# A change to a kernel

A Trainium2 kernel in Tile for eight cores. Each change is traced through the code before it is run; then its result is given, and at the end why.

## The inputs

From the reference program:

~~~python
kernel_name = 'mk_prb_d1_jaxref_r4_0970cb'
_drawn_inputs = setup_float32
def setup_float32(seed: int=0):
    np.random.seed(seed)
    _w = jnp.asarray
    def _L0_attn_setup():
        import jax, jax.numpy as jnp
        import numpy as np
        B, L, D = (2, 512, 256)
        H, HD = (16, 64)
        LD = 64
        key = jax.random.key(0)
        ks = jax.random.split(key, 6)
        s = lambda fan_in: 1.0 / np.sqrt(fan_in)
        x_bld = jax.random.normal(ks[0], (B, L, D), dtype=jnp.float32)
        Wq = jax.random.normal(ks[1], (D, H, HD), dtype=jnp.float32) * s(D)
        Wkv_down = jax.random.normal(ks[2], (D, LD), dtype=jnp.float32) * s(D)
        Wk_up = jax.random.normal(ks[3], (LD, H, HD), dtype=jnp.float32) * s(LD)
        Wv_up = jax.random.normal(ks[4], (LD, H, HD), dtype=jnp.float32) * s(LD)
        Wout = jax.random.normal(ks[5], (H, HD, D), dtype=jnp.float32) * s(H * HD)
        return {'x_bld': x_bld, 'Wq': Wq, 'Wkv_down': Wkv_down, 'Wk_up': Wk_up, 'Wv_up': Wv_up, 'Wout': Wout}
    _L0_attn_in = _L0_attn_setup()
    def _L0_ffn_setup():
        import jax, jax.numpy as jnp
        import numpy as np
        D_MODEL = 256
        key = jax.random.key(0)
        k_x, k_w, k_a1, k_a2 = jax.random.split(key, 4)
        x = jax.random.normal(k_x, (4, 512, D_MODEL), dtype=jnp.float32)
        weight = jax.random.normal(k_w, (D_MODEL, D_MODEL), dtype=jnp.float32) * 0.02
        aux_weight1 = jax.random.normal(k_a1, (D_MODEL, D_MODEL), dtype=jnp.float32) * 0.02
        aux_weight2 = jax.random.normal(k_a2, (D_MODEL, D_MODEL), dtype=jnp.float32) * 0.02
        bias = jnp.zeros((D_MODEL,), dtype=jnp.float32)
        return {'x': x, 'weight': weight, 'aux_weight1': aux_weight1, 'aux_weight2': aux_weight2, 'bias': bias}
    _L0_ffn_in = _L0_ffn_setup()
    _d = {'L0_attn_x_bld': _L0_attn_in['x_bld'], 'L0_attn_Wq': _L0_attn_in['Wq'], 'L0_attn_Wkv_down': _L0_attn_in['Wkv_down'], 'L0_attn_Wk_up': _L0_attn_in['Wk_up'], 'L0_attn_Wv_up': _L0_attn_in['Wv_up'], 'L0_attn_Wout': _L0_attn_in['Wout'], 'L0_ffn_weight': _L0_ffn_in['weight'], 'L0_ffn_aux_weight1': _L0_ffn_in['aux_weight1'], 'L0_ffn_aux_weight2': _L0_ffn_in['aux_weight2'], 'L0_ffn_bias': _L0_ffn_in['bias']}
    _x0 = _d['L0_attn_x_bld']
    _d['L0_attn_x_bld'] = jax.random.normal(jax.random.fold_in(jax.random.key(0), 1), (8, 1024, 256), dtype=_x0.dtype)
    del _x0
    return _d
def setup_float32(seed=0):
    import zlib
    import numpy as np
    out = dict(_drawn_inputs(seed))
    spreads = {'L0_ffn_bias': (0.0, 0.1)}
    factors = {}
    for name, (base, spread) in spreads.items():
        noise = np.random.default_rng([zlib.crc32(name.encode()), seed]).standard_normal(out[name].shape)
        drawn = base * np.exp(spread * noise) if base else spread * noise
        out[name] = jnp.asarray(drawn.astype(out[name].dtype))
    for name, factor in factors.items():
        out[name] = (out[name] * factor).astype(out[name].dtype)
    return out
def setup_inputs():
    return {k: jnp.asarray(v).astype(jnp.bfloat16) for k, v in setup_float32(0).items()}
~~~

## The kernel

This version passes the check below.

~~~python
import random
from contextlib import ExitStack
import concourse.tile as tile
from concourse import bass, mybir
from concourse.libnrt import PhysicalAddress
from concourse.replica_groups import get_dma_mask_from_physical, logical_to_physical_core_id
BF = mybir.dt.bfloat16
F32 = mybir.dt.float32
ACT = mybir.ActivationFunctionType
ALU = mybir.AluOpType
ET = mybir.EngineType
AX = mybir.AxisListType
NC = 4
ORDER = (3, 2, 1, 0)
LAST = ORDER[-1]
R_LO, R_HI = 1e-30, 1e18
NPT = 12
PRIO = (0.084, 0.061, 0.112, 0.088, 0.174, 0, 0.05, -9.0, 3, 2, (0.08, -2.14, 2.85, 1.97), (3, 2, 1), (788878, 366429, 341678, 247364, 142917, 286795, 587786, 433975, 706888, 122797, 999927, 61645, 369650, 177922))
def input_shard_spec():
    all8 = ("core_a", "core_b", "hbm")
    return {
        "L0_attn_x_bld": (all8, None, None),
        "L0_attn_Wv_up": (None, all8, None),
        "L0_attn_Wout": (all8, None, None),
        "L0_ffn_weight": (all8, None),
    }
def kernel(tc, ins, outs):
    nc = tc.nc
    x = ins["L0_attn_x_bld"]
    out = outs[0]
    msgs = [[2 * c, 2 * c + 1] for c in ORDER[:-1]] + [[2 * LAST], [2 * LAST + 1]]
    with tc.sbuf_pool(name="const", bufs=1) as cp:
        recv = [cp.tile([128, 8, 256 * len(m) + (8 if m is msgs[-1] else 0)], BF, name=f"recv{i}")
                for i, m in enumerate(msgs)]
        recvx = cp.tile([128, 8, 2048], BF, name="recvx")
        every = cp.tile([128, 8, 320], BF, name="every")
        flags = recv[NC][:, :, 256:264]
        nc.gpsimd.memset(flags, 1.0)
        with (
            tc.sbuf_pool(name="pp", bufs=NPT) as pp,
            tc.psum_pool(name="ps", bufs=1) as sps,
            tc.psum_pool(name="po", bufs=1) as ops,
            tc.psum_pool(name="pm", bufs=1) as mps,
            tc.collective(replica_groups=[list(range(8))], shared_outs=[r[:] for r in recv] + [recvx[:], every[:]],
                          sems=NC + 3) as cc,
            tc.manual_schedule(engines={ET.PE, ET.Activation, ET.DVE, ET.Pool}),
        ):
            t = body(tc, nc, cc, ins, x, out, recv, recvx, every, cp, pp, sps, ops, mps)
        guard(tc, nc, cp, out, recv[NC], recvx, t)
def guard(tc, nc, cp, out, last, recvx, t):
    lim = cp.tile([128, 4], F32, name="lim")
    bad = cp.tile([128, 1], F32, name="bad")
    one = cp.tile([128, 1], F32, name="one")
    cnt = cp.tile([1, 1], mybir.dt.int32, name="cnt")
    f = last[:, :, 256:264]
    nc.vector.memset(one[:], 1.0)
    nc.vector.tensor_reduce(out=lim[:, 0:1], in_=f[:, :, 0:4], axis=AX.XY, op=ALU.min)
    nc.vector.tensor_reduce(out=lim[:, 1:2], in_=f[:, :, 4:8], axis=AX.XY, op=ALU.max)
    nc.vector.tensor_scalar(out=lim[:, 2:3], in0=lim[:, 0:1], scalar1=R_LO, scalar2=None, op0=ALU.is_ge)
    nc.vector.scalar_tensor_tensor(out=bad[:], in0=lim[:, 1:2], scalar=R_HI, in1=lim[:, 2:3], op0=ALU.is_le, op1=ALU.mult)
    with tc.psum_pool(name="pg", bufs=1) as gps:
        pc = gps.tile([1, 1], F32, name="pc")
        nc.tensor.matmul(pc[:], lhsT=bad[:], rhs=one[:], start=True, stop=True)
        nc.vector.tensor_copy(out=cnt[:], in_=pc[:])
    good = nc.values_load(cnt[0:1, 0:1], skip_runtime_bounds_check_because="only compared, never an address")
    with tc.If(good < 128):
        exact(tc, nc, out, recvx, t)
def exact(tc, nc, out, recvx, t):
    ident, wqk, wvo, wd_sb, wf, bias_sb = t["ident"], t["wqk"], t["every"], t["wd_sb"], t["wf"], t["bias_sb"]
    latT, lat_aug = t["latT"], t["lat_aug"]
    with (
        tc.sbuf_pool(name="fb", bufs=1) as fp,
        tc.psum_pool(name="fs", bufs=1) as fs,
        tc.psum_pool(name="fm", bufs=1) as fm,
    ):
        nc.vector.tensor_copy(out=recvx[:, 0, :], in_=t["x_sb"][:].rearrange("p a b -> p (a b)"))
        allow = fp.tile([128, 2048], BF, name="allow")
        nc.gpsimd.memset(allow[:], 3.0e38)
        nc.gpsimd.affine_select(out=allow[:], in_=allow[:], pattern=[[-1, 2048]], compare_op=ALU.is_ge, fill=-3.0e38,
                                base=1024, channel_multiplier=1)
        xw = fp.tile([128, 8, 256], BF, name="xw")
        xt = fp.tile([128, 1, 256], BF, name="fxt")
        xn = fp.tile([128, 256], BF, name="fxn")
        xT = fp.tile([128, 2, 128], BF, name="fxT")
        xa = fp.tile([128, 2, 1024], BF, name="fxa")
        st = fp.tile([128, 6], F32, name="fst")
        mv = fp.tile([128, 2], F32, name="fmv")
        rs = fp.tile([128, 1], F32, name="frs")
        yacc = fp.tile([128, 8, 256], F32, name="yacc")
        wj = fp.tile([128, 2, 1, 128], BF, name="wj")
        wvj = fp.tile([128, 1, 256], BF, name="wvj")
        qj = fp.tile([128, 1024], BF, name="qj")
        qs = fp.tile([128, 128], BF, name="fqs")
        ss = fp.tile([128, 1024], F32, name="ss")
        nm = fp.tile([128, 1], F32, name="nm")
        p = fp.tile([128, 1024], BF, name="fp")
        pT = fp.tile([128, 8, 128], BF, name="fpT")
        r = fp.tile([128, 1], F32, name="fr")
        on = fp.tile([128, 128], BF, name="fon")
        oT = fp.tile([128, 128], BF, name="foT")
        hb = fp.tile([128, 1, 256], F32, name="fhb")
        with tc.For_i(0, 8, 1) as b:
            nc.vector.tensor_copy(out=xw[:].rearrange("p a b -> p (a b)"), in_=recvx[:, bass.ds(b, 1), :])
            with tc.For_i(0, 8, 1) as i:
                tok = bass.ds(i * 128, 128)
                nc.vector.tensor_copy(out=xt[:], in_=xw[:, bass.ds(i, 1), :])
                nc.vector.bn_stats(out=st[:], in_=xt[:, 0, :])
                nc.vector.bn_aggr(out=mv[:], in_=st[:])
                nc.gpsimd.tensor_scalar_add(rs[:], mv[:, 1:2], 1e-5)
                nc.gpsimd.tensor_tensor(out=rs[:], in0=rs[:], in1=t["nhalf"][:, 0:1], op=ALU.pow)
                nc.vector.tensor_scalar(out=xn[:], in0=xt[:, 0, :], scalar1=mv[:, 0:1], scalar2=rs[:], op0=ALU.subtract,
                                        op1=ALU.mult)
                pt = fm.tile([128, 2, 128], BF, name="t")
                for c in range(2):
                    nc.tensor.transpose(pt[:, c, :], xn[:, c * 128:(c + 1) * 128], ident[:])
                nc.vector.tensor_copy(out=xT[:], in_=pt[:])
                nc.vector.tensor_copy(out=xa[:, :, tok], in_=xT[:])
                pl = fm.tile([128, 448], F32, name="m")
                for c in range(2):
                    nc.tensor.matmul(pl[:, 0:128], lhsT=wd_sb[:, c].rearrange("p a l -> p (a l)"), rhs=xT[:, c, :],
                                     start=(c == 0), stop=(c == 1))
                for c in range(2):
                    nc.tensor.matmul(pl[:, 128:192], lhsT=xT[:, c, :], rhs=wd_sb[:, c, 0, :], start=(c == 0), stop=(c == 1))
                for c in range(2):
                    nc.tensor.matmul(pl[:, 192:448], lhsT=xT[:, c, :], rhs=wf[:, c, :], start=(c == 0), stop=(c == 1))
                nc.vector.tensor_copy(out=latT[:, tok], in_=pl[:, 0:128])
                nc.vector.tensor_copy(out=lat_aug[:, bass.ds(i, 1), 0:64], in_=pl[:, None, 128:192])
                nc.vector.tensor_add(hb[:, 0, :], pl[:, 192:448], bias_sb[:])
                nc.scalar.activation(out=hb[:], in_=hb[:], func=ACT.Tanh)
                nc.vector.tensor_add(yacc[:, bass.ds(i, 1), :], hb[:], xt[:])
            with tc.For_i(0, 8, 1) as j:
                nc.vector.tensor_copy(out=wj[:], in_=wqk[:, :, bass.ds(j, 1), :])
                nc.vector.tensor_copy(out=wvj[:], in_=wvo[:, bass.ds(j, 1), 0:256])
                for i in range(2):
                    pl = fs.tile([128, 1024], F32, name="sp")
                    for c in range(2):
                        nc.tensor.matmul(pl[:, 0:512], lhsT=wj[:, c, 0, :], rhs=xa[:, c, i * 512:(i + 1) * 512],
                                         start=(c == 0), stop=(c == 1))
                    nc.vector.tensor_copy(out=qj[:, i * 512:(i + 1) * 512], in_=pl[:, 0:512])
                with tc.For_i(0, 8, 1) as qt:
                    nc.vector.tensor_copy(out=qs[:], in_=qj[:, bass.ds(qt * 128, 128)])
                    for s in range(2):
                        h = slice(s * 64, s * 64 + 64)
                        sp = fs.tile([128, 1024], F32, name="sp")
                        for k in range(2):
                            nc.tensor.matmul(sp[:, k * 512:(k + 1) * 512], lhsT=qs[h, :], rhs=latT[h, k * 512:(k + 1) * 512],
                                             start=True, stop=True)
                        nc.scalar.activation(out=ss[:], in_=sp[:], func=ACT.Copy, scale=0.125)
                        nc.vector.tensor_tensor(out=ss[:], in0=ss[:], in1=allow[:, bass.ds(1024 - qt * 128, 1024)],
                                                op=ALU.min)
                        nc.vector.tensor_reduce(out=nm[:], in_=ss[:], axis=AX.X, op=ALU.max, negate=True)
                        nc.scalar.activation(out=p[:], in_=ss[:], func=ACT.Exp, bias=nm[:])
                        pt = fm.tile([128, 8, 128], BF, name="t")
                        for kb in range(8):
                            nc.tensor.transpose(pt[:, kb, :], p[:, kb * 128:(kb + 1) * 128], ident[:])
                        nc.vector.tensor_copy(out=pT[:], in_=pt[:])
                        po = fm.tile([128, 65], F32, name="o")
                        for kb in range(8):
                            nc.tensor.matmul(po[:], lhsT=pT[:, kb, :], rhs=lat_aug[:, kb, :], start=(kb == 0), stop=(kb == 7))
                        nc.vector.reciprocal(out=r[:], in_=po[:, 64:65])
                        nc.vector.tensor_scalar_mul(on[:, h], po[:, 0:64], r[:])
                    pt = fm.tile([128, 128], BF, name="t")
                    nc.tensor.transpose(pt[:], on[:], ident[:])
                    nc.vector.tensor_copy(out=oT[:], in_=pt[:])
                    pl = fm.tile([128, 1, 256], F32, name="m")
                    nc.tensor.matmul(pl[:, 0, :], lhsT=oT[:], rhs=wvj[:, 0, :], start=True, stop=True)
                    yq = yacc[:, bass.ds(qt, 1), :]
                    nc.vector.tensor_add(yq, pl[:], yq)
            nc.vector.tensor_copy(out=xw[:], in_=yacc[:])
            nc.sync.dma_start(out=out[bass.ds(b, 1)].rearrange("b (t p) d -> p (b t) d", p=128), in_=xw[:])
def filler_list(start, nb, dl_shift):
    COL = 0.000513
    fs = []
    phase = [0]
    def F(name, cols, deps, evs, outs=None, flex=False):
        fs.append(dict(name=name, cost=cols * COL, deps=deps, evs=evs, outs=outs or [name], ph=phase[0], flex=flex))
    def q(c, j):
        F(("q", c, j), 1024, [("xn", c)] + ([("wqk", j // 2)] if j else []), [("D", 0.6)], [("q", c, j), ("q", c, j + 1)], True)
    def y(c, qb):
        F(("y", c, qb), 2048, [("every",), ("xf", c)] + [("oT", c, j) for j in range(8)], [("D", 0.335)])
    def lat(i):
        F(("lat", i), 768, [("xn", i)], [("D", 0.331), ("D", 0.2)])
    def xn(i):
        F(("xn", i), 512, [("n", i)], [("D", 0.331)], None, True)
    def wqt(jj):
        F(("wqt", jj), 512, [], [("D", 0.331)], None, True)
    def wqk(jj):
        F(("wqk", jj), 512, [("wqt", jj)], [("D", 0.598)], None, True)
    def ffn(i):
        F(("ffn", i), 1024, [("wf",), ("xn", i)], [("D", 0.598)])
    o = ORDER
    lat(0)
    wqt(1)
    xn(1)
    wqk(1)
    F(("n", 2), 0, [("st", 2)], [("D", 0.52)])
    lat(1)
    q(o[0], 2)
    xn(2)
    lat(2)
    for jj in (2, 3):
        wqt(jj)
        wqk(jj)
        q(o[0], 2 * jj)
    for f in fs:
        f["early"] = True
    F(("kvt",), 64, [("wo",)], [("D", 0.26)])
    F(("wvo",), 256, [("kvt",)], [("D", 0.335)])
    F(("w1t",), 64, [("w1",)], [("D", 0.1)])
    F(("w12",), 128, [("w1t",)], [("D", 0.13)])
    F(("wft",), 128, [("w12",)], [("D", 0.13)])
    F(("wf",), 512, [("wfT",)], [("D", 0.331)])
    for j in (0, 2, 4, 6):
        q(o[1], j)
    phase[0] = 1
    ffn(o[0])
    q(o[2], 0)
    y(o[0], 0)
    q(o[2], 2)
    y(o[0], 1)
    q(o[2], 4)
    q(o[2], 6)
    ffn(o[1])
    ffn(o[2])
    phase[0] = 2
    q(o[3], 0)
    y(o[1], 0)
    q(o[3], 2)
    y(o[1], 1)
    q(o[3], 4)
    ffn(o[3])
    q(o[3], 6)
    phase[0] = 3
    y(o[2], 0)
    y(o[2], 1)
    c1, c2, c3 = (start[c] for c in o[1:])
    for ph, (b0, b1) in enumerate([(1, c1 - 1), (c1, c2 - 2), (c2, c3 - 1), (c3, nb - 2)]):
        part = [f for f in fs if f["ph"] == ph]
        tot, acc = sum(f["cost"] for f in part), 0.0
        for f in part:
            acc += f["cost"]
            f["dl"] = b0 + (b1 - b0) * acc / tot + dl_shift[ph]
    return fs
def make_plan(prm):
    b_s, b_pv, b_pvx, b_t, b_f, pen, amp, wait3, look, n_pv, dl_shift, wide, seeds = prm
    G = []
    for c in ORDER:
        for j in range(8):
            G += [(c, j, g) for g in [c] + list(range(c))]
    n0 = ORDER[0] + 1
    G[:2 * n0] = [G[i + k * n0] for i in range(n0) for k in range(2)]
    nb = len(G) // 2
    start = {c: min(i for i, g in enumerate(G) if g[0] == c) // 2 for c in ORDER}
    X2PE, PE2X, SW = 0.16, 0.20, 0.217
    T = {"pe": 7.45, "A": 7.7, "D": 9.14, "Pool": 9.72}
    rdy = {("q", ORDER[0], 0): 7.43, ("q", ORDER[0], 1): 7.7, ("lat", 3): 7.3, ("xn", 3): 5.9, ("xn", 0): 8.09,
           ("n", 1): 9.14, ("st", 2): 9.72, ("wo",): 9.0, ("w1",): 9.5}
    free = {"o": 8.09, "m": 7.76, 0: 6.0, 1: 7.7, 2: 7.43}
    fillers = filler_list(start, nb, dl_shift)
    plan = []
    def run_evs(pe_end, evs, outs):
        t = pe_end
        for e, us in evs:
            T[e] = max(T[e], pe_end + PE2X) + us
            t = max(t, T[e])
        for o in outs:
            rdy[o] = t
        return t
    pvq, nextS, gi = [], 0, 0
    trq, yq = [], []
    hbq = list(ORDER)
    sendq = [(k, ORDER[k]) for k in range(NC - 1)]
    recvq = []
    held, seen, closed, nrm = {}, {}, set(), {}
    sent_x = [0]
    cast = [0.0]
    last_send = [0.0]
    def housekeeping():
        if hbq:
            i = hbq[0]
            if ("ffn", i) in rdy and rdy["ffn", i] + 0.3 <= T["A"]:
                hbq.pop(0)
                plan.append(("ffn_b", i))
                T["A"] += 0.52
                T["Pool"] = max(T["Pool"], T["A"] + 0.18) + 1.1
                rdy["xf", i] = T["Pool"]
        if sendq:
            k, c = sendq[0]
            if all(("y", c, qb) in rdy and rdy["y", c, qb] + 0.3 <= T["pe"] for qb in range(2)):
                sendq.pop(0)
                plan.append(("send", k, c))
                last_send[0] = T["pe"]
                recvq.append((T["pe"] + 4.5, k, c))
        if ("wft",) in rdy and ("wvo",) in rdy and cast[0] == 0 and max(rdy["wft",], rdy["wvo",]) <= T["pe"]:
            cast[0] = T["pe"] + 9.5
            plan.append(("share",))
        if 0 < cast[0] <= T["pe"] and ("every",) not in rdy:
            plan.append(("shared",))
            rdy["every",] = T["pe"] + 0.3
            T["Pool"] = max(T["Pool"], T["pe"]) + 1.2
            rdy["wfT",] = T["Pool"]
        if nextS >= 8 and sent_x[0] == 0:
            sent_x[0] = 1
            plan.append(("send_x",))
        if nextS >= start[ORDER[2]] and sent_x[0] == 1:
            sent_x[0] = 2
            plan.append(("receive_x",))
        if recvq and recvq[0][0] <= T["pe"]:
            _, k, c = recvq.pop(0)
            plan.append(("receive", k, c))
    step = 0
    while gi < len(G) or pvq or trq or yq or fillers:
        if step % 16 == 0:
            rng = random.Random(seeds[min(step // 16, len(seeds) - 1)])
        step += 1
        housekeeping()
        pe = T["pe"]
        cand = []
        def add(key, order, st, kind, arg):
            cand.append((key + rng.gauss(0.0, amp), order, len(cand), st, kind, arg))
        early = any(f.get("early") for f in fillers)
        if gi < len(G) and len(pvq) < NPT - 1:
            gs = G[gi:gi + 2]
            need = [("q", g[0], g[1]) for g in gs] + [("lat", g[2]) for g in gs]
            slots = [0, 1, 2] if gs[0][0] in wide and not early and "p" not in free else [0, 1]
            slots = sorted(slots, key=lambda n: free[n])[:2]
            if all(n in rdy for n in need):
                st = max([pe + SW / 2] + [rdy[n] + X2PE for n in need]
                         + [free[slots[0]] + X2PE, free[slots[1]] + X2PE - 0.262])
                add(st - SW / 2 - b_s, 0, st, "S", slots)
        if "p" not in free and gi < len(G) and G[gi][0] not in wide:
            plan.append(("split",))
            free["p"] = free["q"] = free[2]
        gen = [n for n in "omqp" if n in free and (n != "p" or not (gi >= len(G) or G[gi][0] == LAST))]
        if early:
            gen.append(2)
        bk = min(gen, key=lambda n: free[n])
        bt = free[bk] + X2PE
        if pvq:
            g, ready = pvq[0]
            cj = g[:2]
            st = max(pe, ready + X2PE, bt if cj not in seen else 0)
            if (cj in seen or len(seen) == len(closed)) and ("lat", 2) in rdy:
                add(st - (b_pvx if len(pvq) > n_pv else b_pv), 1, st, "PV", None)
        if trq and trq[0][0] == LAST:
            c, j = trq[0]
            st = max(pe, rdy["on", c, j] + X2PE, bt)
            add(st - 0.3, 2, st, "T1", None)
        elif len(trq) > 1:
            c, j = trq[0]
            st = max(pe, rdy["on", c, j + 1] + X2PE, bt)
            add(st - b_t - 0.3 * (len(trq) - 2), 2, st, "T2", None)
        if yq and ("every",) in rdy:
            st = max(pe, rdy["oT", LAST, yq[0]] + X2PE, free["p"] + X2PE)
            add(st - 0.05, 3, st, "Y", None)
        cur = ORDER.index(G[min(gi, len(G) - 1)][0])
        n = 0
        for f in fillers:
            if f["ph"] > cur or n == look:
                break
            if all(d in rdy for d in f["deps"]):
                st = max([pe, bt if f["cost"] else 0] + [rdy[d] + X2PE for d in f["deps"]])
                add(st - (b_f if f["dl"] <= nextS else 0.0) + pen * n, 4 + n, st, "F", f)
                n += 1
        if not cand:
            return 1e9, None
        _, _, _, st, kind, arg = min(cand, key=lambda z: z[:3])
        if kind == "S":
            arg = list(arg)
            if gs[0][0] in wide and not early and "p" not in free and len(pvq) + 3 <= NPT and gi + 2 < len(G):
                n = [k for k in range(3) if k not in arg][0]
                g = G[gi + 2]
                if (all(k in rdy and rdy[k] < st for k in (("q", g[0], g[1]), ("lat", g[2])))
                        and free[n] + X2PE < max(st, free[arg[1]] + X2PE) + 0.524 + wait3):
                    gs = gs + [g]
                    arg.append(n)
            t = st
            for g, n in zip(gs, arg):
                diag = g[2] == g[0]
                t = max(t, free[n] + X2PE) + (0.197 if diag else 0.262)
                T["A"] = max(T["A"], t + PE2X) + (0.691 if diag else 0.904)
                free[n] = T["A"]
                ready = T["A"]
                if diag:
                    T["Pool"] = max(T["Pool"], T["A"] + 0.18) + 0.58
                    ready = T["Pool"]
                pvq.append((g, ready))
            plan.append(("S", gs, arg))
            pvq.sort(key=lambda z: (ORDER.index(z[0][0]), z[0][1], z[0][2] == z[0][0]))
            T["pe"] = t + SW / 2
            gi += len(gs)
            nextS = gi / 2
        elif kind == "PV":
            g, ready = pvq.pop(0)
            cj = g[:2]
            if cj not in seen:
                held[cj] = bk
                seen[cj] = 0
                free[bk] = 1e9
            plan.append(("PV", g, held[cj]))
            T["pe"] = st + (0.2 if g[2] == g[0] else 0.266)
            seen[cj] += 1
            if seen[cj] == g[0] + 1:
                t = run_evs(T["pe"], [("D", 0.22), ("D", 0.335)], [("on",) + cj])
                free[held[cj]] = t
                closed.add(cj)
                nrm[g[0]] = nrm.get(g[0], 0) + 1
                if nrm[g[0]] == 8:
                    plan.append(("lims", ORDER.index(g[0]), g[0]))
                    T["D"] += 0.25
                trq.append(cj)
        elif kind == "T1":
            c, j = trq.pop(0)
            plan.append(("T", c, j, 1, bk))
            T["pe"] = st + 0.132
            yq.append(j)
            free[bk] = run_evs(T["pe"], [("D", 0.198)], [("oT", c, j)])
        elif kind == "T2":
            c, j = trq.pop(0)
            trq.pop(0)
            plan.append(("T", c, j, 2, bk))
            T["pe"] = st + 0.264
            free[bk] = run_evs(T["pe"], [("D", 0.331)], [("oT", c, j), ("oT", c, j + 1)])
        elif kind == "Y":
            plan.append(("Y", yq.pop(0)))
            T["pe"] = st + 0.263
        else:
            fillers.remove(arg)
            evs, eng = arg["evs"], "D"
            if arg["flex"] and T["A"] < st and T["D"] > st + arg["cost"] + 0.2:
                evs, eng = [("A", 0.478)], "A"
            plan.append(("F", arg["name"], bk, eng if arg["flex"] else None))
            if arg["cost"]:
                T["pe"] = st + arg["cost"]
            t = run_evs(T["pe"], evs, arg["outs"])
            if arg["cost"]:
                free[bk] = t
    end = T["pe"]
    while sendq or recvq or hbq:
        T["pe"] += 0.5
        T["A"] = max(T["A"], T["pe"])
        housekeeping()
    return max(end, last_send[0] + 4.0), plan
def body(tc, nc, cc, ins, x, out, recv, recvx, every, cp, pp, sps, ops, mps):
    warm = cp.tile([128, 512], BF, name="warm")
    nc.vector.memset(warm[:], 0.0)
    x_sb = cp.tile([128, 8, 256], BF, name="x_sb")
    xr = x[0].rearrange("(t p) d -> p t d", p=128)
    kw_sb = cp.tile([64, 1024], BF, name="kw_sb")
    wv_sb = cp.tile([64, 128], BF, name="wv_sb")
    wq_sb = cp.tile([128, 2, 1024], BF, name="wq_sb")
    wqr = ins["L0_attn_Wq"].rearrange("(c p) h k -> p c (h k)", p=128)
    wd_sb = cp.tile([128, 2, 2, 64], BF, name="wd_sb")
    wdr = ins["L0_attn_Wkv_down"].rearrange("(c p) l -> p c l", p=128)
    wo_sb = cp.tile([128, 256], BF, name="wo_sb")
    w1_sb = cp.tile([32, 256], BF, name="w1_sb")
    w2_sb = cp.tile([128, 2, 256], BF, name="w2_sb")
    w3_sb = cp.tile([128, 2, 256], BF, name="w3_sb")
    bias_sb = cp.tile([128, 256], BF, name="bias_sb")
    ident = cp.tile([128, 128], BF, name="ident")
    def ld_x(i, eng):
        eng.dma_start(out=x_sb[:, 2 * i:2 * i + 2, :], in_=xr[:, 2 * i:2 * i + 2, :])
    ld_x(3, nc.sync)
    nc.scalar.dma_start(out=kw_sb[:], in_=ins["L0_attn_Wk_up"].rearrange("c h k -> c (h k)"))
    ld_x(0, nc.sync)
    nc.scalar.dma_start(out=wq_sb[:, :, 0:512], in_=wqr[:, :, 0:512])
    ld_x(1, nc.sync)
    nc.scalar.dma_start(out=wd_sb[:, :, 0, :], in_=wdr)
    ld_x(2, nc.sync)
    nc.sync.dma_start(out=wq_sb[:, :, 512:1024], in_=wqr[:, :, 512:1024])
    nc.sync.dma_start(out=wv_sb[:], in_=ins["L0_attn_Wv_up"].rearrange("c h k -> c (h k)"))
    nc.sync.dma_start(out=wo_sb[:], in_=ins["L0_attn_Wout"].rearrange("s k o -> (s k) o"))
    nc.sync.dma_start(out=w1_sb[:], in_=ins["L0_ffn_weight"][:, :])
    nc.sync.dma_start(out=w2_sb[:], in_=ins["L0_ffn_aux_weight1"].rearrange("(c p) o -> p c o", p=128))
    nc.sync.dma_start(out=w3_sb[:], in_=ins["L0_ffn_aux_weight2"].rearrange("(c p) o -> p c o", p=128))
    nc.sync.dma_start(out=bias_sb[:], in_=ins["L0_ffn_bias"][None, :].to_broadcast([128, 256]))
    nhalf = cp.tile([128, 2], F32, name="nhalf")
    nc.gpsimd.memset(nhalf[:], -0.5)
    nc.gpsimd.memset(ident[:], 1.0)
    nc.gpsimd.affine_select(out=ident[:], in_=ident[:], pattern=[[-1, 128]], compare_op=ALU.is_equal,
                            fill=0.0, base=0, channel_multiplier=1)
    wkbd = cp.tile([128, 8, 128], BF, name="wkbd")
    wvbd = cp.tile([128, 128], BF, name="wvbd")
    nc.vector.memset(wkbd[:], 0.0)
    nc.vector.memset(wvbd[:], 0.0)
    lat_aug = cp.tile([128, 8, 65], BF, name="lat_aug")
    nc.vector.memset(lat_aug[:, :, 64:65], 1.0)
    def at(n):
        return lambda shape, dt: {"m": mps, "o": ops, "s2": s2ps}.get(n, sps).tile(shape, dt, name=n)
    bank = ["m"]
    def misc(shape, dt):
        if bank[0] == 2:
            return s2ps.tile(shape, dt, name="s2")
        return {"m": mps, "o": ops}.get(bank[0], late_pool[0]).tile(shape, dt, name=bank[0])
    late_pool = [None]
    wide = ExitStack()
    s2ps = wide.enter_context(tc.psum_pool(name="ps2", bufs=1))
    narrow = ExitStack()
    def split_slot():
        wide.close()
        late_pool[0] = narrow.enter_context(tc.psum_pool(name="pl", bufs=1))
    bns = cp.tile([128, 8, 6], F32, name="bns")
    mv = cp.tile([128, 8, 2], F32, name="mv")
    rstd = cp.tile([128, 8, 1], F32, name="rstd")
    xn = cp.tile([128, 8, 256], BF, name="xn")
    xnT = cp.tile([128, 2, 1024], BF, name="xnT")
    def ln_bn(t):
        nc.vector.bn_stats(out=bns[:, t, :], in_=x_sb[:, t, :])
        nc.vector.bn_aggr(out=mv[:, t, :], in_=bns[:, t, :])
    def ln_rstd(i):
        t2 = slice(2 * i, 2 * i + 2)
        nc.gpsimd.tensor_scalar_add(rstd[:, t2, :], mv[:, t2, 1:2], 1e-5)
        nc.gpsimd.tensor_tensor(out=rstd[:, t2, :], in0=rstd[:, t2, :], in1=nhalf[:, :, None], op=ALU.pow)
    def ln_stats(i):
        ln_bn(2 * i)
        ln_bn(2 * i + 1)
        ln_rstd(i)
    def ln_norm(i, eng):
        for t in (2 * i, 2 * i + 1):
            eng.tensor_scalar(out=xn[:, t, :], in0=x_sb[:, t, :], scalar1=mv[:, t, 0:1],
                              scalar2=rstd[:, t, :], op0=ALU.subtract, op1=ALU.mult)
    def evac(eng, out_, in_):
        if eng == "A":
            nc.scalar.copy(out=out_, in_=in_)
        else:
            nc.vector.tensor_copy(out=out_, in_=in_)
    def xn_t(i, alloc, eng):
        pt = alloc([128, 2, 2, 128], BF)
        for c in range(2):
            for k in range(2):
                nc.tensor.transpose(pt[:, c, k, :], xn[:, 2 * i + k, c * 128:(c + 1) * 128], ident[:])
        evac(eng, xnT[:, :, i * 256:(i + 1) * 256], pt[:].rearrange("p c k q -> p c (k q)"))
    wqT = cp.tile([128, 8, 2, 128], BF, name="wqT")
    wqk = cp.tile([128, 2, 8, 128], BF, name="wqk")
    mine = cp.tile([128, 320], BF, name="mine")
    w12T = cp.tile([128, 2, 32], BF, name="w12T")
    w1T = cp.tile([128, 2, 32], BF, name="w1T")
    wfT = cp.tile([128, 2, 256], BF, name="wfT")
    wf = cp.tile([128, 2, 256], BF, name="wf")
    xf = cp.tile([128, 8, 256], F32, name="xf")
    def kv_t(dst, src, alloc, engs):
        pt = alloc([128, 8, 64], BF)
        for j in range(8):
            nc.tensor.transpose(pt[:, j, :], src[:, j * 128:(j + 1) * 128], ident[0:64, 0:64])
        for a in range(2):
            for s in range(2):
                h = slice(s * 64, s * 64 + 64)
                evac(engs[a], dst[h, 4 * a:4 * a + 4, h], pt[h, 4 * a:4 * a + 4, :])
    def wq_t(jj, alloc, eng):
        pt = alloc([128, 2, 2, 128], BF)
        for k in range(2):
            for c in range(2):
                nc.tensor.transpose(pt[:, k, c, :], wq_sb[:, c, (2 * jj + k) * 128:(2 * jj + k + 1) * 128], ident[:])
        evac(eng, wqT[:, 2 * jj:2 * jj + 2].rearrange("p a b c -> p (a b c)"), pt[:].rearrange("p a b c -> p (a b c)"))
    def wqk_mm(jj, alloc, eng):
        pw = alloc([128, 2, 2, 128], F32)
        for c in range(2):
            for i in range(2):
                nc.tensor.matmul(pw[:, c, i, :], lhsT=wqT[:, 2 * jj + i, c, :], rhs=wkbd[:, 2 * jj + i, :], start=True,
                                 stop=True)
        evac(eng, wqk[:, :, 2 * jj:2 * jj + 2, :], pw[:])
    latT = cp.tile([128, 1024], BF, name="latT")
    def lat(i, alloc, engs):
        pl = alloc([128, 384], F32)
        q = slice(i * 256, i * 256 + 256)
        for c in range(2):
            nc.tensor.matmul(pl[:, 0:256], lhsT=wd_sb[:, c, :, :].rearrange("p a l -> p (a l)"),
                             rhs=xnT[:, c, q], start=(c == 0), stop=(c == 1))
        for k in range(2):
            t = 2 * i + k
            for c in range(2):
                nc.tensor.matmul(pl[:, 256 + 64 * k:320 + 64 * k], lhsT=xnT[:, c, t * 128:(t + 1) * 128],
                                 rhs=wd_sb[:, c, 0, :], start=(c == 0), stop=(c == 1))
        evac(engs[0], latT[:, q], pl[:, 0:256])
        evac(engs[1], lat_aug[:, 2 * i:2 * i + 2, 0:64], pl[:, 256:384].rearrange("p (a b) -> p a b", a=2))
    def wv_t():
        pt = misc([128, 64], BF)
        nc.tensor.transpose(pt[:], wv_sb[:], ident[0:64, 0:64])
        for h in (slice(0, 64), slice(64, 128)):
            nc.vector.tensor_copy(out=wvbd[h, h], in_=pt[h, :])
    def wvo_mm():
        pw = misc([128, 256], F32)
        nc.tensor.matmul(pw[:], lhsT=wvbd[:], rhs=wo_sb[:], start=True, stop=True)
        nc.vector.tensor_copy(out=mine[:, 0:256], in_=pw[:])
    def w1_t():
        pt = misc([128, 2, 32], BF)
        for k in range(2):
            nc.tensor.transpose(pt[:, k, :], w1_sb[:, k * 128:(k + 1) * 128], ident[0:32, 0:32])
        nc.vector.tensor_copy(out=w1T[:], in_=pt[:])
    def wf_mm(dst, lh, rh):
        pw = misc([128, 2, 32], F32)
        for m in range(2):
            for c in range(2):
                nc.tensor.matmul(pw[:, m, :], lhsT=lh[:, c, m * 128:(m + 1) * 128], rhs=rh[:, c, :],
                                 start=(c == 0), stop=(c == 1))
        nc.vector.tensor_copy(out=dst, in_=pw[:])
    def wf_t():
        pt = misc([128, 2, 2, 128], BF)
        for c in range(2):
            for m in range(2):
                nc.tensor.transpose(pt[:, c, m, :], wfT[:, m, c * 128:(c + 1) * 128], ident[:])
        nc.vector.tensor_copy(out=wf[:].rearrange("p a b -> p (a b)"), in_=pt[:].rearrange("p a b c -> p (a b c)"))
    def share():
        cc.remote_dma_broadcast_einops(every[:], mine[:], remote_sem=cc.sems[NC + 2], repeat="R p f -> S p R f")
    def shared():
        cc.wait_inc(cc.sems[NC + 2], 16, acquire=[every[:]])
        for m in range(2):
            nc.gpsimd.tensor_copy(out=wfT[:, m, :].rearrange("p (r i) -> p r i", r=8),
                                  in_=every[:, :, 256 + 32 * m:288 + 32 * m])
    hbs = {}
    def ffn_a(i):
        pf = misc([128, 2, 256], F32)
        for k in range(2):
            for c in range(2):
                t = 2 * i + k
                nc.tensor.matmul(pf[:, k, :], lhsT=xnT[:, c, t * 128:(t + 1) * 128], rhs=wf[:, c, :],
                                 start=(c == 0), stop=(c == 1))
        hbs[i] = cp.tile([128, 2, 256], F32, name=f"hb{i}")
        nc.vector.tensor_add(hbs[i][:], pf[:], bias_sb[:, None, :].to_broadcast([128, 2, 256]))
    def ffn_b(i):
        nc.scalar.activation(out=hbs[i][:], in_=hbs[i][:], func=ACT.Tanh)
        nc.gpsimd.tensor_add(xf[:, 2 * i:2 * i + 2, :], hbs[i][:], x_sb[:, 2 * i:2 * i + 2, :])
    qT = cp.tile([128, NC, 8, 256], BF, name="qT")
    def qproj(c, j, eng="D", alloc=misc):
        pq = alloc([128, 2, 256], F32)
        for i in range(2):
            for k in range(2):
                nc.tensor.matmul(pq[:, i, :], lhsT=wqk[:, k, j + i, :], rhs=xnT[:, k, c * 256:(c + 1) * 256],
                                 start=(k == 0), stop=(k == 1))
        evac(eng, qT[:, c, j:j + 2, :], pq[:])
    rall = cp.tile([128, NC, 8, 2, 2], F32, name="rall")
    outt = cp.tile([128, NC, 2, 256], BF, name="outt")
    on2 = [cp.tile([128, 2, 8, 128], BF, name=f"on{i}") for i in range(2)]
    oT2 = [cp.tile([128, 8, 256], BF, name=f"oT{i}") for i in range(2)]
    ons = {c: on2[ORDER.index(c) % 2] for c in range(NC)}
    oTs = {c: oT2[ORDER.index(c) % 2] for c in range(NC)}
    outl = cp.tile([128, 264], BF, name="outl")
    lims = outl[:, 256:264]
    def y_half(c, qb):
        py = misc([128, 256], F32)
        for j in range(8):
            nc.tensor.matmul(py[:], lhsT=oTs[c][:, j, qb * 128:(qb + 1) * 128], rhs=every[:, j, 0:256],
                             start=(j == 0), stop=(j == 7))
        nc.vector.tensor_add(outt[:, c, qb], py[:], xf[:, 2 * c + qb, :])
    def send(msgs):
        for arm in tc.SwitchCoreId([ET.Pool, ET.SP], n=128):
            me = arm.logical % 8
            base = arm.logical - me
            dst = logical_to_physical_core_id(base, arm.node_id_4)
            dpa = PhysicalAddress.from_phys(dst, node_id=arm.node_id_4)
            for ci, c, tt in msgs:
                lo, hi = tt[0] - 2 * c, tt[-1] - 2 * c + 1
                if me == 0:
                    orr = out.rearrange("b (t p) d -> p b t d", p=128)
                    nc.sync.dma_start(out=orr[:, 0, tt[0]:tt[-1] + 1, :],
                                      in_=outl[:, None, 0:256] if ci == NC else outt[:, c, lo:hi])
                else:
                    mask = get_dma_mask_from_physical(arm.pa.phys, dst)
                    src = outl[:] if ci == NC else outt[:, c, lo:hi].rearrange("p a b -> p (a b)")
                    cc.remote_dma(recv[ci][:, me], src, remote_sem=cc.sems[ci],
                                  pid=dpa.pnc, routing_id=dpa.rid, dma_engine_mask=mask)
    def receive(msgs):
        for arm in tc.SwitchCoreId([ET.Pool, ET.SP, ET.Activation], n=128):
            me = arm.logical % 8
            base = arm.logical - me
            dst = logical_to_physical_core_id(base, arm.node_id_4)
            if me == 0:
                inc = 0
                for r in range(1, 8):
                    p = logical_to_physical_core_id(base + r, arm.node_id_4)
                    inc += bin(get_dma_mask_from_physical(p, dst)).count("1")
                orr = out.rearrange("b (t p) d -> p b t d", p=128)
                for ci, tt, eng in msgs:
                    cc.wait_entry_barrier(synchronizes=[recv[ci][:]])
                    cc.wait_inc(cc.sems[ci], inc, acquire=[recv[ci][:]])
                    for i, t in enumerate(tt):
                        eng.dma_start(out=orr[:, 1:8, t, :], in_=recv[ci][:, 1:8, i * 256:(i + 1) * 256])
                    if ci == NC:
                        nc.gpsimd.tensor_copy(out=recv[NC][:, 0, 256:264], in_=outl[:, 256:264])
    def send_x():
        for arm in tc.SwitchCoreId([ET.Pool], n=128):
            me = arm.logical % 8
            base = arm.logical - me
            dst = logical_to_physical_core_id(base, arm.node_id_4)
            dpa = PhysicalAddress.from_phys(dst, node_id=arm.node_id_4)
            if me != 0:
                mask = get_dma_mask_from_physical(arm.pa.phys, dst)
                cc.remote_dma(recvx[:, me], x_sb[:].rearrange("p a b -> p (a b)"), remote_sem=cc.sems[NC + 1],
                              pid=dpa.pnc, routing_id=dpa.rid, dma_engine_mask=mask)
    def receive_x():
        for arm in tc.SwitchCoreId([ET.Pool], n=128):
            me = arm.logical % 8
            base = arm.logical - me
            dst = logical_to_physical_core_id(base, arm.node_id_4)
            if me == 0:
                cc.wait_entry_barrier(synchronizes=[recvx[:]])
                inc = 0
                for r in range(1, 8):
                    p = logical_to_physical_core_id(base + r, arm.node_id_4)
                    inc += bin(get_dma_mask_from_physical(p, dst)).count("1")
                cc.wait_inc(cc.sems[NC + 1], inc, acquire=[recvx[:]])
    def s_part(c, j, g, n):
        sp = (s2ps if n == 2 else sps).tile([128, 2, 512], F32, name=f"s{n}")
        pt = pp.tile([128, 2, 512], BF, name="pt")
        if g < c:
            blocks = [(2 * g, 0, 0), (2 * g + 1, 256, 0)]
            w = 512
        else:
            blocks = [(2 * c, 0, 0), (2 * c + 1, 256, 128)]
            w = 384
        for kb, col, q0 in blocks:
            for s in range(2):
                h = slice(s * 64, s * 64 + 64)
                nc.tensor.matmul(sp[:, s, col:col + 256 - q0], lhsT=latT[h, kb * 128:(kb + 1) * 128],
                                 rhs=qT[h, c, j, q0:256], start=True, stop=True)
        nc.scalar.activation(out=pt[:, :, 0:w], in_=sp[:, :, 0:w], func=ACT.Exp, scale=0.125)
        if g == c:
            v = pt[:].rearrange("p s (b q) -> p s b q", b=2)[:, :, :, 0:128]
            nc.gpsimd.affine_select(out=v, in_=v, pattern=[[0, 2], [0, 2], [1, 128]], compare_op=ALU.is_ge,
                                    fill=0.0, base=0, channel_multiplier=-1)
        return pt, blocks
    pos = {}
    seen = {}
    def pv_part(c, j, pt, blocks):
        first = (c, j) not in pos
        if first:
            pos[c, j] = misc([128, 2, 2, 65], F32)
            seen[c, j] = 0
        po = pos[c, j]
        for kb, col, q0 in blocks:
            for qb in range(q0 // 128, 2):
                for s in range(2):
                    o = col + qb * 128 - q0
                    nc.tensor.matmul(po[:, qb, s, :], lhsT=pt[:, s, o:o + 128], rhs=lat_aug[:, kb, :],
                                     start=first, stop=True, skip_group_check=True)
                    first = False
        seen[c, j] += 1
        if seen[c, j] == c + 1:
            nc.vector.reciprocal(out=rall[:, c, j], in_=po[:, :, :, 64])
            nc.vector.tensor_mul(ons[c][:, :, j, :].rearrange("p b (s k) -> p b s k", s=2), po[:, :, :, 0:64],
                                 rall[:, c, j][:, :, :, None].to_broadcast([128, 2, 2, 64]))
            return True
        return False
    def tr(c, j, n=2):
        pt = misc([128, n, 256], BF)
        for i in range(n):
            for qb in range(2):
                nc.tensor.transpose(pt[:, i, qb * 128:(qb + 1) * 128], ons[c][:, qb, j + i, :], ident[:])
        nc.vector.tensor_copy(out=oTs[c][:, j:j + n, :], in_=pt[:, :, :])
    ws = s2ps.tile([128, 2, 512], F32, name="s2")
    for _ in range(6):
        nc.tensor.matmul(ws[:, 0, :], lhsT=warm[:, 0:128], rhs=warm[:], start=True, stop=True)
    def dummy(n):
        pd = ops.tile([128, 256], F32, name="o")
        for _ in range(n):
            nc.tensor.matmul(pd[:], lhsT=warm[:, 0:128], rhs=warm[:, 0:256], start=True, stop=True)
    ln_stats(3)
    ln_stats(0)
    nc.gpsimd.tensor_copy(out=wd_sb[:, :, 1, :], in_=wd_sb[:, :, 0, :])
    kv_t(wkbd, kw_sb, at("m"), "AA")
    dummy(3)
    wq_t(0, at("s1"), "A")
    ln_norm(3, nc.vector)
    ln_bn(2)
    xn_t(3, at("s0"), "D")
    wqk_mm(0, at("o"), "A")
    ln_norm(0, nc.vector)
    ln_bn(3)
    ln_rstd(1)
    ln_bn(4)
    lat(3, at("m"), "AD")
    for i, n in enumerate(("s2", "s1")):
        pq = at(n)([128, 256], F32)
        for k in range(2):
            nc.tensor.matmul(pq[:], lhsT=wqk[:, k, i, :], rhs=xnT[:, k, 768:1024], start=(k == 0), stop=(k == 1))
        evac("A", qT[:, 3, i, :], pq[:])
    xn_t(0, at("o"), "D")
    ln_bn(5)
    ln_rstd(2)
    ln_norm(1, nc.vector)
    ylast = []
    def y_last(j, halves=(0, 1)):
        if not ylast:
            ylast.append(late_pool[0].tile([128, 2, 256], F32, name="p"))
        for qb in halves:
            nc.tensor.matmul(ylast[0][:, qb, :], lhsT=oTs[LAST][:, j, qb * 128:(qb + 1) * 128], rhs=every[:, j, 0:256],
                             start=(j == 0 and qb == 0), stop=(j == 7), skip_group_check=True)
    fill = {"q": lambda c, j, e: qproj(c, j, e), "lat": lambda i: lat(i, misc, "DD"), "xn": lambda i, e: xn_t(i, misc, e),
            "wqt": lambda jj, e: wq_t(jj, misc, e), "wqk": lambda jj, e: wqk_mm(jj, misc, e),
            "n": lambda i: ln_norm(i, nc.vector), "kvt": wv_t, "w1t": w1_t, "wvo": wvo_mm,
            "w12": lambda: wf_mm(w12T[:], w2_sb, w1T),
            "wft": lambda: wf_mm(mine[:, 256:320].rearrange("p (a b) -> p a b", a=2), w3_sb, w12T), "wf": wf_t,
            "ffn": ffn_a, "y": y_half}
    tiles = {}
    for step in make_plan(PRIO)[1]:
        kind, a = step[0], step[1:]
        if kind == "S":
            for g, n in zip(*a):
                tiles[g] = s_part(*g, n)
        elif kind == "PV":
            bank[0] = a[1]
            pv_part(a[0][0], a[0][1], *tiles.pop(a[0]))
        elif kind == "T":
            bank[0] = a[3]
            tr(*a[:3])
        elif kind == "Y":
            y_last(*a)
        elif kind == "F":
            bank[0] = a[1]
            fill[a[0][0]](*a[0][1:], *([a[2]] if a[2] else []))
        elif kind == "lims":
            ra = rall[:, a[1]].rearrange("p a b c -> p (a b c)")
            nc.vector.tensor_reduce(out=lims[:, a[0]:a[0] + 1], in_=ra, axis=AX.X, op=ALU.min)
            nc.vector.tensor_reduce(out=lims[:, 4 + a[0]:5 + a[0]], in_=ra, axis=AX.X, op=ALU.max)
        elif kind == "share":
            share()
        elif kind == "shared":
            shared()
        elif kind == "split":
            split_slot()
        elif kind == "ffn_b":
            ffn_b(*a)
        elif kind == "send":
            send([(a[0], a[1], (2 * a[1], 2 * a[1] + 1))])
        elif kind == "receive":
            receive([(a[0], (2 * a[1], 2 * a[1] + 1), nc.sync)])
        elif kind == "send_x":
            send_x()
        else:
            receive_x()
    c = LAST
    for qb in range(2):
        nc.vector.tensor_add(outl[:, 0:256] if qb else outt[:, c, 0], ylast[0][:, qb, :], xf[:, 2 * c + qb, :])
    send([(NC - 1, c, (2 * c,)), (NC, c, (2 * c + 1,))])
    receive([(NC - 1, (2 * c,), nc.sync), (NC, (2 * c + 1,), nc.scalar)])
    narrow.close()
    return dict(ident=ident, wqk=wqk, every=every, wd_sb=wd_sb, wf=wf, bias_sb=bias_sb, x_sb=x_sb, xnT=xnT, latT=latT,
                lat_aug=lat_aug, xf=xf, nhalf=nhalf)
~~~

## The check

Each version is built for the chip and then run in the instruction-level simulator with its race detector on. The run must end, and the outputs must be finite and agree with the reference within bounds. A version can fail by a data race, a semaphore race, a deadlock, NaN or inf, wrong values, a read of memory that it has not written, or a refusal by the build. The simulator fills memory that was never written with NaN and refuses most reads of bytes that still belong to an earlier tile. Tile gives a tile its slot at its first write; tiles of one tag take their slots in the order in which the code first writes them, while other ready work may be reordered; a deadlock over slots is found when the kernel is built.

## Change 1, to the kernel above

~~~diff
--- before.py
+++ after.py
@@ -272,7 +272,7 @@
     sendq = [(k, ORDER[k]) for k in range(NC - 1)]
     recvq = []
     held, seen, closed, nrm = {}, {}, set(), {}
-    sent_x = [0]
+    sent_x, stores = [0], [0.0]
     cast = [0.0]
     last_send = [0.0]
     def housekeeping():
@@ -305,8 +305,9 @@
         if nextS >= start[ORDER[2]] and sent_x[0] == 1:
             sent_x[0] = 2
             plan.append(("receive_x",))
-        if recvq and recvq[0][0] <= T["pe"]:
+        if recvq and (recvq[0][0] <= T["pe"] or (gi >= len(G) and recvq[0][0] - 3.5 <= T["pe"])):
             _, k, c = recvq.pop(0)
+            stores[0] = max(T["pe"], last_send[0] + 3.6) + 1.1 + 2.55
             plan.append(("receive", k, c))
     step = 0
     while gi < len(G) or pvq or trq or yq or fillers:
@@ -405,7 +406,7 @@
                 free[held[cj]] = t
                 closed.add(cj)
                 nrm[g[0]] = nrm.get(g[0], 0) + 1
-                if nrm[g[0]] == 8:
+                if nrm[g[0]] == 8 and g[0] != LAST:
                     plan.append(("lims", ORDER.index(g[0]), g[0]))
                     T["D"] += 0.25
                 trq.append(cj)
@@ -415,6 +416,8 @@
             T["pe"] = st + 0.132
             yq.append(j)
             free[bk] = run_evs(T["pe"], [("D", 0.198)], [("oT", c, j)])
+            if j == 7:
+                plan.append(("lims", ORDER.index(LAST), LAST))
         elif kind == "T2":
             c, j = trq.pop(0)
             trq.pop(0)
@@ -440,7 +443,9 @@
         T["pe"] += 0.5
         T["A"] = max(T["A"], T["pe"])
         housekeeping()
-    return max(end, last_send[0] + 4.0), plan
+    arr0 = end + 0.535 + 2.3
+    d0 = max(stores[0], arr0 + 1.1) + 1.27
+    return max(d0, arr0 + 1.25 + 1.1) + 1.27, plan
 def body(tc, nc, cc, ins, x, out, recv, recvx, every, cp, pp, sps, ops, mps):
     warm = cp.tile([128, 512], BF, name="warm")
     nc.vector.memset(warm[:], 0.0)
@@ -509,8 +514,8 @@
         nc.vector.bn_aggr(out=mv[:, t, :], in_=bns[:, t, :])
     def ln_rstd(i):
         t2 = slice(2 * i, 2 * i + 2)
-        nc.gpsimd.tensor_scalar_add(rstd[:, t2, :], mv[:, t2, 1:2], 1e-5)
-        nc.gpsimd.tensor_tensor(out=rstd[:, t2, :], in0=rstd[:, t2, :], in1=nhalf[:, :, None], op=ALU.pow)
+        nc.gpsimd.scalar_tensor_tensor(out=rstd[:, t2, :], in0=mv[:, t2, 1:2], scalar=1e-5, in1=nhalf[:, :, None],
+                                       op0=ALU.add, op1=ALU.pow)
     def ln_stats(i):
         ln_bn(2 * i)
         ln_bn(2 * i + 1)
@@ -758,12 +763,17 @@
     ln_stats(0)
     nc.gpsimd.tensor_copy(out=wd_sb[:, :, 1, :], in_=wd_sb[:, :, 0, :])
     kv_t(wkbd, kw_sb, at("m"), "AA")
-    dummy(3)
+    dummy(2)
     wq_t(0, at("s1"), "A")
+    dummy(1)
     ln_norm(3, nc.vector)
     ln_bn(2)
     xn_t(3, at("s0"), "D")
-    wqk_mm(0, at("o"), "A")
+    for c, n in enumerate(("o", "s2")):
+        pw = at(n)([128, 2, 128], F32)
+        for i in range(2):
+            nc.tensor.matmul(pw[:, i, :], lhsT=wqT[:, i, c, :], rhs=wkbd[:, i, :], start=True, stop=True)
+        evac("DA"[c], wqk[:, c, 0:2, :], pw[:])
     ln_norm(0, nc.vector)
     ln_bn(3)
     ln_rstd(1)
~~~

### Trace

1. The hunks, in order.
   - `stores = [0.0]` is added beside `sent_x`. It is plan-model state only.
   - `housekeeping` may pop `recvq` up to 3.5 model µs earlier once `gi >= len(G)`. This moves a `receive` step, which touches `recv[k]`, `cc.sems[k]`, Pool, SP and Activation.
   - `lims` for `LAST` moves from the closing PV to after the transpose with `j == 7`. It touches `rall[:, 3]` and columns 3 and 7 of `lims` in `outl`.
   - The first value returned by `make_plan` changes.
   - `ln_rstd` becomes one Pool `scalar_tensor_tensor` on `mv`, `nhalf` and `rstd`.
   - `dummy(3)` is split into 2 and 1, around `wq_t(0)`, on tag `o`.
   - `wqk_mm(0)` becomes two tiles `[128, 2, 128]` F32 on tags `o` and `s2`, evacuated by DVE and ScalarE into `wqk[:, c, 0:2, :]`.

2. Plan names. `stores` is bound in `make_plan` before `housekeeping` is called, and it is changed by item assignment, so no local shadow arises. `gi` and `G` are read in the closure; both are assigned before the first call inside the `while`. The new return uses `end` and `stores`, and the body takes only `make_plan(PRIO)[1]`. The changed estimate therefore selects nothing on the chip.

3. Does an earlier `receive` overtake its own `send`? `recvq.append((T["pe"] + 4.5, k, c))` sits directly after `plan.append(("send", k, c))`. The new test `recvq[0][0] - 3.5 <= T["pe"]` means at least 1.0 after the send, so send k precedes receive k in the plan. The queue is popped from the front, so k runs 0, 1, 2.

4. Can the earlier wait close a cycle between cores? Only `me == 0` reaches `cc.wait_inc(cc.sems[ci], inc, ...)`; cores 1 to 7 go through an empty arm.
   - Core 0 therefore waits on sends from cores that never wait on core 0's receives or stores. The data they need from core 0 is its part of `every`.
   - `y` needs `("every",)`, and that is set only by the `shared` step, which follows `share`. A `send` needs both `y` halves, so `share` lies before any receive in core 0's plan.
   - Pool on core 0 may stall in the receive. With `gi >= len(G)` every S step is already emitted, and so every diagonal `affine_select` stands before it. A later `ffn_b` or the last send is only delayed.
   - No core waits on a wait of its own here. The cycle question closes at the empty arms for `me != 0`.

5. Semaphore values. `receive` still waits for the full `inc`, summed over ranks 1 to 7, on its own `cc.sems[ci]`. Each of the messages 0 to 4 has its own index, `NC + 1` carries `recvx`, and `NC + 2` carries `every`, which makes seven in all (`sems=NC + 3`). Moving the step earlier changes no increment, so no other message can fill the count. The stores read `recv[ci]` after `acquire=[recv[ci][:]]`.

6. Is `rall` for `LAST` complete at the moved `lims`? `LAST` is 0, and each `(0, j)` has one part because `seen == g[0] + 1` is 1.
   - S takes j in ascending order, and `pvq.sort` orders by chunk and then j, so the closes run j = 0, 1, ..., 7.
   - `trq` receives them in that order. The earlier chunks contribute eight entries each, taken in pairs, so `trq[0][0] == LAST` first holds at j = 0.
   - At T1 with j = 7, all eight `nc.vector.reciprocal(out=rall[:, c, j], ...)` have been emitted. `lims` lands before the `Y` of j = 7.

7. Does `lims` still come once, and before its reader? T1 runs only for `LAST`, and j = 7 occurs once. The old place is now excluded by `g[0] != LAST`. The indices are `ORDER.index(0)` = 3, so columns 3 and 7 are written; columns 0 to 2 and 4 to 6 come from the other chunks. The reader is the final `send([... (NC, c, (2 * c + 1,))])`, traced after the whole plan loop, and then the copy `in_=outl[:, 256:264]`. Nothing unwritten is sent.

8. Does a shifted model clock damage bank use? `T["D"]` loses 0.25 late in the run, which can reorder late steps. An open accumulation keeps its bank at `free[bk] = 1e9` until it closes, so no other tile of that tag is planned between. Slots themselves follow tile releases, so a different plan takes no slot from a live tile. An empty candidate list would return `None`; in the tail, PV, T1 and Y each have a candidate as their inputs become ready.

9. The fused `ln_rstd`. `in0=mv[:, t2, 1:2]` is [128, 2, 1], `in1=nhalf[:, :, None]` is [128, 2, 1], and the output is the same shape, all F32 in SBUF. The arithmetic is (var + 1e-5) raised to -0.5, the same order as the removed pair.
   - GpSimd has no PSUM operand here. Both `mv` and `nhalf` are written before use: `mv` by `bn_aggr`, and `nhalf` by a Pool memset.
   - The removed pair read back `rstd` on Pool; that dependence vanishes with it.
   - Is the three-operand form with `pow` taken by this engine? The Trainium skill does not say. The printed lines show Pool running `pow` on two tensors and an add with an immediate, and the operation is visible in no refusing line. This stays a residual risk of refusal.

10. `dummy`. Each call makes a fresh `o` tile, written by PE and read by nobody. `kv_t` uses `m` and `wq_t(0)` uses `s1`, so the second `dummy` only precedes the `o` tile of the split product. PE writes follow one another in program order.

11. The split product. For c = 0, `pw` is in `o`; for c = 1 it is in `s2`. Each is 2 × 128 × 4 = 1024 bytes, inside one bank. The matmul operands `wqT[:, i, c, :]` and `wkbd[:, i, :]` match `wqk_mm(0)` with jj = 0. `start=True` clears `has_written` bits for the whole bank in the quadrants written, but each column range takes a single matmul, so nothing is lost. Destination `wqk[:, c, 0:2, :]` is [128, 2, 128], equal to `pw`.

12. Slot order on `s2`: warm `ws`, then this tile, then `at("s2")` for query 0. That last matmul needs `wqk[:, 1, 0, :]`, written by the very ScalarE copy that frees `s2`, so no circle forms. On `o`, the DVE copy stands after the `xn_t(3)` copy and before `ln_norm(0)`; its inputs come from PE and ScalarE work that does not wait on it. The two evacuations read different banks. PSUM stays at s0, s1 and s2 with two banks each plus `o` and `m`, eight in all. The body-level `c` is reset by `c = LAST`, and the helpers take their own `c`.

13. Weighing. No printed line gives a race or a cycle. The riskiest new access is the moved `lims` feeding `outl`, closed by the last `send` being traced after the plan loop. The open doubt is the Pool instruction form in step 9. The forecast is a pass.

Verdict before the run: it passes the check (chance of passing: 84 in 100).

### Result

The version was refused by the build.

~~~text
ValueError: I-195: Engine Pool is invalid for TensorScalarPtr instruction. Must be DVE. A scalar_tensor_tensor runs only on the Vector engine (DVE), and the compiler refuses the program. Use nc.vector.scalar_tensor_tensor
~~~

## Trying a fix

Step 9 of the trace left this open as its residual risk: whether Pool takes the three-operand form. Refusal I-195 answers it: `nc.gpsimd.scalar_tensor_tensor` in `ln_rstd` becomes a TensorScalarPtr instruction, which must be on DVE. The power was shown only on Pool, so the repair restores the add and `pow` pair there.

~~~diff
--- before.py
+++ after.py
@@ -515,6 +515,6 @@
     def ln_rstd(i):
         t2 = slice(2 * i, 2 * i + 2)
-        nc.gpsimd.scalar_tensor_tensor(out=rstd[:, t2, :], in0=mv[:, t2, 1:2], scalar=1e-5, in1=nhalf[:, :, None],
-                                       op0=ALU.add, op1=ALU.pow)
+        nc.gpsimd.tensor_scalar_add(rstd[:, t2, :], mv[:, t2, 1:2], 1e-5)
+        nc.gpsimd.tensor_tensor(out=rstd[:, t2, :], in0=rstd[:, t2, :], in1=nhalf[:, :, None], op=ALU.pow)
     def ln_stats(i):
         ln_bn(2 * i)
~~~

The two Pool instructions are the ones the passing version built and ran, with the same shapes and the same result, so I-195 has no line left to name. The remaining hunks have not yet been run, among them the earlier `receive`, the moved `lims`, and the split product on tags `o` and `s2`. Slots there are freed by copies whose inputs do not wait on the new tiles. A second fault hidden behind the refusal is the main risk, and it looks small. Chance of passing: 88 in 100.

The patched version passed the check.

The run confirms that restoring the Pool pair cures the fault and that the other hunks pass together; none was tested alone, and the patched version was not run on a chip. It gives up only the fused `ln_rstd`; no other Pool line needs mending. The forecast's "freed by copies whose inputs do not wait on the new tiles" is false: `evac("DA"[c], wqk[:, c, 0:2, :], pw[:])` reads those tiles. Their slots' earlier tiles, from `dummy` and `ws`, have no reader.

## Why change 1 failed

The build's refusal supplies the rule: it is about the pair of engine and instruction form, and it objects to no shape, dtype or memory. All four calls of `ln_rstd` are traced before the plan loop, so no plan could avoid it. Before the change these lines were protected by using two forms that the build accepts on Pool, an add with an immediate and a two-tensor `pow`.

On a chip. The build refuses this version, so no program exists and nothing reaches a chip.

The trace in hindsight. Step 9 reached the deciding line and asked the right question: "Is the three-operand form with `pow` taken by this engine?" It then weighed the line as a residual risk. It reasoned from Pool running an add with an immediate and a two-tensor `pow`, and from "the operation is visible in no refusing line". Legality of the parts does not establish legality of the fused form.

The printed code held a hint. Its only other `scalar_tensor_tensor` is `nc.vector.scalar_tensor_tensor(out=bad[:], ...)` in `guard`, while the Pool code of `ln_rstd` used two separate instructions. That suggests the engine limit but does not prove it.

Step 4 errs in saying that Pool "may stall in the receive". By default `cc.wait_inc` executes nothing and holds no engine; later accesses on that core to the acquired `recv[ci]` wait for the count. Its conclusion of no cycle is unharmed.

Step 13 called the moved `lims` the riskiest new access. The patched version passed with that move in place; the fault was the doubt left open beside it, to which the forecast of a pass gave too little weight.

Step 1 names the wrong slice. The moved step is `("lims", ORDER.index(LAST), LAST)` and its reader takes `rall[:, a[1]]`, so it touches `rall[:, 0]`, while 3 and 7 are only the columns of `lims`. The checks in steps 6 and 7 do not depend on that slip.

Step 8 is too general in saying that an open accumulation keeps its bank at `free[bk] = 1e9`: that holds for the PV tiles only. The `ylast` tile on `p` is kept clear because `gen` leaves out `p` once the plan has reached `LAST`. Its conclusion is unharmed.

To carry over. When a change fuses two Pool instructions into a `scalar_tensor_tensor`, check that this fused form exists on Pool: the build takes it on the Vector engine only, even where Pool accepts the add and the power as separate instructions.
